# RNN input product and its evacuation re-blocked by column slice, with double-buffered xr_sliced

A Trainium2 kernel in raw Bass, reviewed for correctness before it was run.

## The reference

~~~python
import numpy as np
import jax
import jax.numpy as jnp
def _softmax(x, axis=-1):
    return jax.nn.softmax(x, axis=axis)
def _gelu(x):
    return jax.nn.gelu(x, approximate=True)
def _silu(x):
    return jax.nn.silu(x)
def _sigmoid(x):
    return jax.nn.sigmoid(x)
def _layernorm(x, axis=-1, eps=1e-05):
    m = jnp.mean(x, axis=axis, keepdims=True)
    v = jnp.var(x, axis=axis, keepdims=True)
    return (x - m) / jnp.sqrt(v + eps)
def _scatter_add(tgt, idx, src, axis=0):
    return tgt.at[idx].add(src)
def _segment_sum(src, seg, n):
    return jax.ops.segment_sum(src, seg, n)
kernel_name = 'mk_cond_resid_d2_seqx_r2_a05498'
def setup_inputs(seed: int=0):
    np.random.seed(seed)
    _w = jnp.asarray
    def _rec_inputs():
        import jax
        import jax.numpy as jnp
        _rk = jax.random.key(seed)
        x = -0.000125 + 0.9999 * jax.random.normal(jax.random.fold_in(_rk, 1), (32, 128, 512), jnp.float32)
        _lenS = 128 - jax.random.randint(jax.random.fold_in(_rk, 7), (32,), 0, max(1, 128 // 4) + 1, jnp.int32)
        _lenS2 = 128 - jax.random.randint(jax.random.fold_in(_rk, 8), (32,), 0, max(1, 128 // 4) + 1, jnp.int32)
        cond_1024 = -0.00493535 + 1.00056 * jax.random.normal(jax.random.fold_in(_rk, 11), (32, 512), jnp.float32)
        return (x, cond_1024)
    x, cond_1024 = _rec_inputs()
    def _L0_cond_setup():
        import jax, jax.numpy as jnp
        import numpy as np
        N, T, D, H = (64, 256, 512, 512)
        key = jax.random.key(seed)
        k1, k2, k3, k4 = jax.random.split(key, 4)
        x = jax.random.normal(k1, (N, T, D), dtype=jnp.float32)
        h0 = jax.random.normal(k2, (N, H), dtype=jnp.float32)
        Wx = jax.random.normal(k3, (D, H), dtype=jnp.float32) / np.sqrt(D)
        Wh = jax.random.normal(k4, (H, H), dtype=jnp.float32) / np.sqrt(H)
        b = jnp.zeros((H,), dtype=jnp.float32)
        return {'x': x, 'h0': h0, 'Wx': Wx, 'Wh': Wh, 'b': b}
    _L0_cond_all = _L0_cond_setup()
    _L0_cond_in = {k: v for k, v in _L0_cond_all.items() if k in ('Wx', 'Wh', 'b')}
    del _L0_cond_all
    def _L1_cond_setup():
        import jax, jax.numpy as jnp
        import numpy as np
        import math
        N, T, D, H = (64, 256, 512, 512)
        key = jax.random.key(seed)
        k1, k2, k3, k4 = jax.random.split(key, 4)
        x = jax.random.normal(k1, (N, T, D), dtype=jnp.float32)
        h0 = jax.random.normal(k2, (N, H), dtype=jnp.float32)
        Wx = jax.random.normal(k3, (D, 4 * H), dtype=jnp.float32) / math.sqrt(D)
        Wh = jax.random.normal(k4, (H, 4 * H), dtype=jnp.float32) / math.sqrt(H)
        b = jnp.zeros((4 * H,), dtype=jnp.float32)
        return {'x': x, 'h0': h0, 'Wx': Wx, 'Wh': Wh, 'b': b}
    _L1_cond_all = _L1_cond_setup()
    _L1_cond_in = {k: v for k, v in _L1_cond_all.items() if k in ('Wx', 'Wh', 'b')}
    del _L1_cond_all
    return {'x': x, 'cond_1024': cond_1024, 'L0_cond_Wx': _L0_cond_in['Wx'], 'L0_cond_Wh': _L0_cond_in['Wh'], 'L0_cond_b': _L0_cond_in['b'], 'L1_cond_Wx': _L1_cond_in['Wx'], 'L1_cond_Wh': _L1_cond_in['Wh'], 'L1_cond_b': _L1_cond_in['b']}
def reference(x, cond_1024, L0_cond_Wx, L0_cond_Wh, L0_cond_b, L1_cond_Wx, L1_cond_Wh, L1_cond_b):
    import jax
    import jax.numpy as jnp
    def _L0_cond_ref(x, h0, Wx, Wh, b):
        import jax, jax.numpy as jnp
        import numpy as np
        N, T, D, H = (64, 256, 512, 512)
        xW = jnp.einsum('ntd,dh->nth', x, Wx) + b
        xW_t = jnp.swapaxes(xW, 0, 1)
        def step(prev_h, xw):
            next_h = jnp.tanh(prev_h @ Wh + xw)
            return (next_h, next_h)
        _, h_t = jax.lax.scan(step, h0, xW_t)
        return jnp.swapaxes(h_t, 0, 1)
    def _L1_cond_ref(x, h0, Wx, Wh, b):
        import jax, jax.numpy as jnp
        import numpy as np
        import math
        N, T, D, H = (64, 256, 512, 512)
        Hdim = h0.shape[1]
        xW = jnp.einsum('ntd,dg->ntg', x, Wx) + b
        def step(carry, xw_t):
            prev_h, prev_c = carry
            a = xw_t + prev_h @ Wh
            i = jax.nn.sigmoid(a[:, :Hdim])
            f = jax.nn.sigmoid(a[:, Hdim:2 * Hdim])
            o = jax.nn.sigmoid(a[:, 2 * Hdim:3 * Hdim])
            g = jnp.tanh(a[:, 3 * Hdim:])
            next_c = f * prev_c + i * g
            next_h = o * jnp.tanh(next_c)
            return ((next_h, next_c), next_h)
        c0 = jnp.zeros_like(h0)
        _, hs = jax.lax.scan(step, (h0, c0), jnp.swapaxes(xW, 0, 1))
        return jnp.swapaxes(hs, 0, 1)
    x = x + _L0_cond_ref(x, cond_1024, L0_cond_Wx, L0_cond_Wh, L0_cond_b)
    x = x + _L1_cond_ref(x, cond_1024, L1_cond_Wx, L1_cond_Wh, L1_cond_b)
    return x
_drawn_inputs = setup_inputs
def setup_inputs(seed=0):
    import zlib
    import numpy as np
    out = dict(_drawn_inputs(seed))
    spreads = {'L0_cond_b': (0.0, 0.1), 'L1_cond_b': (0.0, 0.295)}
    factors = {}
    for name, (base, spread) in spreads.items():
        noise = np.random.default_rng([zlib.crc32(name.encode()), seed]).standard_normal(out[name].shape)
        drawn = base * np.exp(spread * noise) if base else spread * noise
        out[name] = jnp.asarray(drawn.astype(out[name].dtype))
    for name, factor in factors.items():
        out[name] = (out[name] * factor).astype(out[name].dtype)
    return out
~~~

## The kernel before

This version passed the check below.

~~~python
from contextlib import ExitStack
import concourse.bass as bass
from concourse import mybir
ALU = mybir.AluOpType
ACT = mybir.ActivationFunctionType
F32 = mybir.dt.float32
F32R = mybir.dt.float32r
P = 128
TG = 4
STAGES = 5
DMA = 16
def rnn_lstm_kernel(nc, x, h0, WxR, WhR, bR, WxL, WhL, bL, out):
    B, T, D = x.shape
    H = WhR.shape[0]
    J = H // P
    G = WhL.shape[1] // H
    GU = G * P
    NG = T // TG
    assert D == H and B * J == P and TG * B == P and J == TG and GU == 512
    ctx = ExitStack()
    with ctx:
        def sb(name, shape, dt=F32):
            return ctx.enter_context(nc.sbuf_tensor(name, shape, dt))
        def bank(name):
            return ctx.enter_context(nc.psum_tensor(name, [P, 512], F32))
        def sem(name):
            return ctx.enter_context(nc.semaphore(name))
        wxl_hi = sb("wxl_hi", [P, J, G * H], F32R)
        wxl_lo = sb("wxl_lo", [P, J, G * H], F32R)
        whl = sb("whl", [P, J, G * H])
        wxr_hi = sb("wxr_hi", [P, J, H], F32R)
        wxr_lo = sb("wxr_lo", [P, J, H], F32R)
        whr = sb("whr", [P, J, H])
        bias_l = sb("bias_l", [P, J, G, P])
        bias_r = sb("bias_r", [P, H])
        ident = sb("ident", [P, P])
        x_rows = sb("x_rows", [P, D])
        xT_hi = sb("xT_hi", [P, J, P], F32R)
        xT_lo = sb("xT_lo", [P, J, P], F32R)
        xT = sb("xT", [P, J, TG, B])
        yT = sb("yT", [P, J, TG, B])
        yT_hi = sb("yT_hi", [P, J, P], F32R)
        yT_lo = sb("yT_lo", [P, J, P], F32R)
        xr_sliced = sb("xr_sliced", [P, TG, P])
        xl_sliced = [sb("xl_sliced0", [P, TG, GU]), sb("xl_sliced1", [P, TG, GU])]
        x_sliced = sb("x_sliced", [P, TG, P])
        y_sliced = [sb("y_sliced0", [P, TG, P]), sb("y_sliced1", [P, TG, P])]
        result = sb("result", [P, TG, P])
        h0_sliced = sb("h0_sliced", [P, P])
        pre_r = sb("pre_r", [P, P])
        h_r = sb("h_r", [P, P])
        hT_r = sb("hT_r", [P, J, B])
        pre_l = sb("pre_l", [P, GU])
        gates = sb("gates", [P, GU])
        fc = sb("fc", [P, P])
        ig = sb("ig", [P, P])
        c = sb("c", [P, P])
        tanh_c = sb("tanh_c", [P, P])
        h_l = sb("h_l", [P, P])
        hT_l = sb("hT_l", [P, J, B])
        stage = xl_sliced
        ps_l = bank("ps_l")
        ps_r = bank("ps_r")
        ps_tr = bank("ps_tr")
        ps_tl = bank("ps_tl")
        ps_xt = bank("ps_xt")
        ps_xr = bank("ps_xr")
        ps_xl = [bank("ps_xl0"), bank("ps_xl1")]
        s_h0 = sem("h0_loaded")
        s_wxr = sem("wxr_loaded")
        s_whr = sem("whr_loaded")
        s_wxl = [sem("wxl_loaded0"), sem("wxl_loaded1")]
        s_whl = sem("whl_loaded")
        s_bias_r = sem("bias_r_loaded")
        s_bias_l = sem("bias_l_loaded")
        s_ident0 = sem("ident_zeroed")
        s_ident = sem("ident_ready")
        s_c0 = sem("c_zeroed")
        w_hi = sem("weights_high")
        w_split = sem("weights_split")
        x_rows_in = sem("x_rows_in")
        x_sliced_in = sem("x_sliced_in")
        x_T = sem("x_transposed")
        xT_high = sem("xT_high")
        xT_split = sem("xT_split")
        xT_whole = sem("xT_whole")
        xr_mm = sem("xr_product")
        xr_out = sem("xr_evacuated")
        rnn_mm = sem("rnn_product")
        rnn_pre = sem("rnn_preactivation")
        rnn_h = sem("rnn_h")
        rnn_T = sem("rnn_h_transposed")
        rnn_hT = sem("rnn_hT")
        y_done = sem("y_step")
        yT_done = sem("yT_step")
        yT_high = sem("yT_high")
        yT_split = sem("yT_split")
        xl_mm = sem("xl_product")
        xl_out = sem("xl_evacuated")
        lstm_mm = sem("lstm_product")
        lstm_pre = sem("lstm_preactivation")
        lstm_act = sem("lstm_activation")
        lstm_fc = sem("lstm_products_of_c")
        lstm_c = sem("lstm_c")
        lstm_h = sem("lstm_h")
        lstm_T = sem("lstm_h_transposed")
        lstm_hT = sem("lstm_hT")
        out_done = sem("out_step")
        stored = sem("out_stored")
        FIRST_FULL, LAST_FULL = STAGES, NG - 2
        def schedule(eng, step):
            for n in range(FIRST_FULL):
                step(n, n)
            assert (LAST_FULL + 1 - FIRST_FULL) % 2 == 0
            with eng.Fori(FIRST_FULL, LAST_FULL, 2) as n:
                step(n, FIRST_FULL)
                step(n + 1, FIRST_FULL + 1)
            for n in range(LAST_FULL + 1, NG + STAGES - 1):
                step(n, n)
        def works(at, stage_of):
            return 0 <= at - stage_of < NG
        def wait(eng, s, value):
            if not (isinstance(value, int) and value <= 0):
                eng.wait_ge(s, value)
        def sliced_dram(t, first):
            v = t.rearrange("b t (j u) -> j b t u", j=J)
            return [v[j, :, bass.ds(first, TG), :] for j in range(J)]
        block = ctx.enter_context(nc.Block())
        @block.sync
        def _(sp):
            def load_x_rows(group):
                src = x[:, bass.ds(group * TG, TG), :].rearrange("b t d -> t b d")
                sp.dma_start(x_rows[:, :], src).then_inc(x_rows_in, DMA)
            def load_x_sliced(group):
                for j, src in enumerate(sliced_dram(x, group * TG)):
                    sp.dma_start(x_sliced[j * B:(j + 1) * B, :, :], src).then_inc(x_sliced_in, DMA)
            def load_wxl(k):
                sp.dma_start(stage[(k + 1) % 2][:, :, :].rearrange("p a n -> p (a n)"),
                             WxL[k * P:(k + 1) * P, :]).then_inc(s_wxl[k % 2], DMA)
            def store(group):
                sp.wait_ge(out_done, TG * (group + 1))
                for j, dst in enumerate(sliced_dram(out, group * TG)):
                    sp.dma_start(dst, result[j * B:(j + 1) * B, :, :]).then_inc(stored, DMA)
            load_x_rows(0)
            for j in range(J):
                sp.dma_start(h0_sliced[j * B:(j + 1) * B, :], h0[:, j * P:(j + 1) * P]).then_inc(s_h0, DMA)
            sp.dma_start(stage[0][:, :, :], WxR.rearrange("(k p) n -> p k n", p=P)).then_inc(s_wxr, DMA)
            sp.dma_start(whr[:, :, :], WhR.rearrange("(k p) n -> p k n", p=P)).then_inc(s_whr, DMA)
            sp.dma_start(bias_r[:, :], bass.AP(tensor=bR.tensor, offset=0, ap=[[0, P], [1, H]])).then_inc(s_bias_r, DMA)
            for j in range(J):
                sp.dma_start(bias_l[:, j, :, :], bass.AP(tensor=bL.tensor, offset=j * P, ap=[[0, P], [H, G], [1, P]])
                             ).then_inc(s_bias_l, DMA)
            load_wxl(0)
            sp.wait_ge(w_split, 1)
            load_wxl(1)
            sp.dma_start(whl[:, :, :], WhL.rearrange("(k p) n -> p k n", p=P)).then_inc(s_whl, DMA)
            def body(n, at):
                if at == 2:
                    for k in (2, 3):
                        sp.wait_ge(w_split, k)
                        load_wxl(k)
                if works(at, 1):
                    wait(sp, y_done, (n - 1) * TG)
                    load_x_sliced(n - 1)
                if works(at, 4):
                    store(n - 4)
                if works(at + 1, 0):
                    sp.wait_ge(x_T, J * (n + 1))
                    load_x_rows(n + 1)
            schedule(sp, body)
            sp.wait_ge(stored, DMA * J * NG)
        def per_step(step):
            def body(n, at):
                for t in range(TG):
                    step(n, at, t)
            return body
        @block.gpsimd
        def _(pool):
            nc.gpsimd.memset(ident[:, :], 0.0).then_inc(s_ident0, 1)
            pool.wait_ge(s_ident0, 1)
            nc.gpsimd.affine_select(out=ident[:, :], in_=ident[:, :], compare_op=ALU.not_equal, fill=1.0, base=0,
                                    pattern=[[-1, P]], channel_multiplier=1).then_inc(s_ident, 1)
            def step(n, at, t):
                if works(at, 4):
                    s = (n - 4) * TG + t
                    if t == 0:
                        wait(pool, stored, DMA * J * (n - 4))
                    pool.wait_ge(lstm_h, s + 1)
                    nc.gpsimd.tensor_tensor(result[:, t, :], y_sliced[at % 2][:, t, :], h_l[:, :], ALU.add).then_inc(out_done, 1)
                if works(at, 2):
                    s = (n - 2) * TG + t
                    if t == 0:
                        pool.wait_ge(x_sliced_in, DMA * J * (n - 1))
                    if works(at, 4):
                        pool.wait_ge(out_done, (n - 4) * TG + t + 1)
                    pool.wait_ge(rnn_h, s + 1)
                    nc.gpsimd.tensor_tensor(y_sliced[at % 2][:, t, :], x_sliced[:, t, :], h_r[:, :], ALU.add).then_inc(y_done, 1)
                    if t == 0:
                        pool.wait_ge(xT_whole, n - 1)
                        wait(pool, yT_split, n - 2)
                    pool.wait_ge(rnn_hT, s + 2)
                    nc.gpsimd.tensor_tensor(yT[:, :, t, :], xT[:, :, t, :], hT_r[:, :, :], ALU.add).then_inc(yT_done, 1)
                if t == TG - 1:
                    if works(at, 1):
                        pool.wait_ge(xT_split, n)
                        if works(at, 2):
                            pool.wait_ge(yT_done, (n - 1) * TG)
                        nc.gpsimd.tensor_tensor(xT[:, :, :, :].rearrange("p k t b -> p (k t b)"),
                                                xT_hi[:, :, :].bitcast(F32).rearrange("p k m -> p (k m)"),
                                                xT_lo[:, :, :].bitcast(F32).rearrange("p k m -> p (k m)"),
                                                ALU.add).then_inc(xT_whole, 1)
            schedule(pool, per_step(step))
        @block.scalar
        def _(act):
            def split_high(loaded, value, src, dst):
                act.wait_ge(loaded, value)
                nc.scalar.activation(dst, src, ACT.Copy).then_inc(w_hi, 1)
            split_high(s_wxr, DMA, stage[0][:, :, :], wxr_hi[:, :, :])
            act.wait_ge(rnn_T, 1)
            nc.scalar.activation(hT_r[:, :, :].rearrange("p k b -> p (k b)"), ps_tr[:, 0:P], ACT.Copy).then_inc(rnn_hT, 1)
            def step(n, at, t):
                if works(at, 4):
                    s = (n - 4) * TG + t
                    act.wait_ge(lstm_pre, 2 * s + 1)
                    nc.scalar.activation(gates[:, 0:2 * P], pre_l[:, 0:2 * P], ACT.Sigmoid).then_inc(lstm_act, 1)
                    act.wait_ge(lstm_pre, 2 * s + 2)
                    nc.scalar.activation(gates[:, 3 * P:GU], pre_l[:, 3 * P:GU], ACT.Tanh).then_inc(lstm_act, 1)
                    nc.scalar.activation(gates[:, 2 * P:3 * P], pre_l[:, 2 * P:3 * P], ACT.Sigmoid).then_inc(lstm_act, 1)
                    act.wait_ge(lstm_c, s + 1)
                    nc.scalar.activation(tanh_c[:, :], c[:, :], ACT.Tanh).then_inc(lstm_act, 1)
                if works(at, 2):
                    s = (n - 2) * TG + t
                    act.wait_ge(rnn_pre, s + 1)
                    wait(act, y_done, s)
                    nc.scalar.activation(h_r[:, :], pre_r[:, :], ACT.Tanh).then_inc(rnn_h, 1)
                    act.wait_ge(rnn_T, s + 2)
                    wait(act, yT_done, s)
                    nc.scalar.activation(hT_r[:, :, :].rearrange("p k b -> p (k b)"), ps_tr[:, 0:P],
                                         ACT.Copy).then_inc(rnn_hT, 1)
                if at == 2:
                    split_high(s_wxl[t % 2], DMA * (t // 2 + 1), stage[(t + 1) % 2][:, :, :].rearrange("p a n -> p (a n)"),
                               wxl_hi[:, t, :])
                if t == TG - 1:
                    if works(at, 2):
                        act.wait_ge(yT_done, (n - 1) * TG)
                        if works(at, 3):
                            act.wait_ge(xl_mm, (n - 2) * J)
                        nc.scalar.activation(yT_hi[:, :, :].rearrange("p k m -> p (k m)"),
                                             yT[:, :, :, :].rearrange("p k t b -> p (k t b)"), ACT.Copy).then_inc(yT_high, 1)
                    if works(at, 0):
                        act.wait_ge(x_T, (n + 1) * J)
                        if works(at, 1):
                            act.wait_ge(xT_whole, n)
                        nc.scalar.activation(xT_hi[:, :, :].rearrange("p k m -> p (k m)"), ps_xt[:, :],
                                             ACT.Copy).then_inc(xT_high, 1)
            schedule(act, per_step(step))
        @block.vector
        def _(dve):
            nc.vector.memset(c[:, :], 0.0).then_inc(s_c0, 1)
            def split_low(src, high, dst):
                return nc.vector.tensor_tensor(dst, src, high.bitcast(F32), ALU.subtract)
            dve.wait_ge(w_hi, 1)
            split_low(stage[0][:, :, :], wxr_hi[:, :, :], wxr_lo[:, :, :]).then_inc(w_split, 1)
            dve.wait_ge(rnn_hT, 1)
            nc.vector.tensor_copy(hT_l[:, :, :], hT_r[:, :, :]).then_inc(lstm_hT, 1)
            dve.wait_ge(s_bias_r, DMA)
            dve.wait_ge(s_bias_l, DMA * J)
            def step(n, at, t):
                if works(at, 4):
                    s = (n - 4) * TG + t
                    if at == 4 and t == 0:
                        dve.wait_ge(s_c0, 1)
                    if t == 0:
                        dve.wait_ge(xl_out, J * (n - 3))
                    dve.wait_ge(lstm_mm, s + 1)
                    for half in (0, 1):
                        cols = slice(half * 2 * P, (half + 1) * 2 * P)
                        nc.vector.tensor_tensor(pre_l[:, cols], ps_l[:, cols], xl_sliced[at % 2][:, t, cols],
                                                ALU.add).then_inc(lstm_pre, 1)
                    dve.wait_ge(lstm_act, 4 * s + 1)
                    nc.vector.tensor_tensor(fc[:, :], gates[:, P:2 * P], c[:, :], ALU.mult).then_inc(lstm_fc, 1)
                    dve.wait_ge(lstm_act, 4 * s + 2)
                    nc.vector.tensor_tensor(ig[:, :], gates[:, 0:P], gates[:, 3 * P:GU], ALU.mult).then_inc(lstm_fc, 1)
                    dve.wait_ge(lstm_fc, 2 * s + 2)
                    nc.vector.tensor_tensor(c[:, :], fc[:, :], ig[:, :], ALU.add).then_inc(lstm_c, 1)
                if works(at, 2):
                    s = (n - 2) * TG + t
                    if t == 0:
                        dve.wait_ge(xr_out, n - 1)
                    dve.wait_ge(rnn_mm, s + 1)
                    nc.vector.tensor_tensor(pre_r[:, :], ps_r[:, 0:P], xr_sliced[:, t, :], ALU.add).then_inc(rnn_pre, 1)
                if works(at, 4):
                    s = (n - 4) * TG + t
                    dve.wait_ge(lstm_act, 4 * s + 4)
                    wait(dve, out_done, s)
                    nc.vector.tensor_tensor(h_l[:, :], gates[:, 2 * P:3 * P], tanh_c[:, :], ALU.mult).then_inc(lstm_h, 1)
                    dve.wait_ge(lstm_T, s + 1)
                    nc.vector.tensor_copy(hT_l[:, :, :].rearrange("p k b -> p (k b)"), ps_tl[:, 0:P]).then_inc(lstm_hT, 1)
                if works(at, 3):
                    dve.wait_ge(xl_mm, (n - 3) * J + t + 1)
                    for q in range(TG):
                        rows = slice(q * B, (q + 1) * B)
                        done = nc.vector.tensor_tensor(
                            xl_sliced[(at - 3) % 2][t * B:(t + 1) * B, q, :], ps_xl[t % 2][rows, :],
                            bias_l[rows, t, :, :].rearrange("p g u -> p (g u)"), ALU.add)
                    done.then_inc(xl_out, 1)
                if at == 2:
                    dve.wait_ge(w_hi, t + 2)
                    split_low(stage[(t + 1) % 2][:, :, :].rearrange("p a n -> p (a n)"), wxl_hi[:, t, :],
                              wxl_lo[:, t, :]).then_inc(w_split, 1)
                if t == TG - 1:
                    if works(at, 1):
                        dve.wait_ge(xr_mm, n)
                        for q in range(TG):
                            for j in range(J):
                                rows, cols = slice(q * B, (q + 1) * B), slice(j * P, (j + 1) * P)
                                done = nc.vector.tensor_tensor(xr_sliced[j * B:(j + 1) * B, q, :], ps_xr[rows, cols],
                                                               bias_r[rows, cols], ALU.add)
                        done.then_inc(xr_out, 1)
                    if works(at, 2):
                        dve.wait_ge(yT_high, n - 1)
                        split_low(yT[:, :, :, :].rearrange("p k t b -> p (k t b)"),
                                  yT_hi[:, :, :].rearrange("p k m -> p (k m)"),
                                  yT_lo[:, :, :].rearrange("p k m -> p (k m)")).then_inc(yT_split, 1)
                    if works(at, 0):
                        dve.wait_ge(xT_high, n + 1)
                        split_low(ps_xt[:, :], xT_hi[:, :, :].rearrange("p k m -> p (k m)"),
                                  xT_lo[:, :, :].rearrange("p k m -> p (k m)")).then_inc(xT_split, 1)
            schedule(dve, per_step(step))
        @block.tensor
        def _(pe):
            def recurrent(ps, hT, w, cols):
                for k in range(J):
                    for j in range(J):
                        last = nc.tensor.matmul(ps[j * B:(j + 1) * B, 0:cols], hT[:, k, :], w(k, j),
                                                start=(k == 0), stop=(k == J - 1))
                return last
            def whr_slice(k, j):
                return whr[:, k, j * P:(j + 1) * P]
            def whl_slice(k, j):
                return whl[:, k, :].rearrange("p (g j u) -> p j g u", j=J, u=P)[:, j, :, :]
            def wxl_slice(w, k, j):
                return w[:, k, :].rearrange("p (g j u) -> p j g u", j=J, u=P)[:, j, :, :]
            def input_product(ps, hi, lo, w_high, w_low, k):
                nc.tensor.matmul(ps[:, :], hi, w_high, start=(k == 0), stop=False)
                nc.tensor.matmul(ps[:, :], lo, w_high, start=False, stop=False)
                return nc.tensor.matmul(ps[:, :], hi, w_low, start=False, stop=(k == J - 1))
            pe.wait_ge(s_ident, 1)
            pe.wait_ge(s_h0, DMA * J)
            nc.tensor.transpose(ps_tr[:, 0:P], h0_sliced[:, :], ident[:, :]).then_inc(rnn_T, 1)
            def step(n, at, t):
                if works(at, 4):
                    s = (n - 4) * TG + t
                    if at == 4 and t == 0:
                        pe.wait_ge(s_whl, DMA)
                    pe.wait_ge(lstm_hT, s + 1)
                    recurrent(ps_l, hT_l, whl_slice, GU).then_inc(lstm_mm, 1)
                if works(at, 2):
                    s = (n - 2) * TG + t
                    if at == 2 and t == 0:
                        pe.wait_ge(s_whr, DMA)
                    pe.wait_ge(rnn_hT, s + 1)
                    recurrent(ps_r, hT_r, whr_slice, P).then_inc(rnn_mm, 1)
                if works(at, 3):
                    if at == 3 and t == 0:
                        pe.wait_ge(w_split, 1 + J)
                    if t == 0:
                        pe.wait_ge(yT_split, n - 2)
                    if at > 3 or t >= 2:
                        pe.wait_ge(xl_out, (n - 3) * J + t - 1)
                    for k in (0, 1):
                        input_product(ps_xl[t % 2], yT_hi[:, k, :], yT_lo[:, k, :],
                                      wxl_slice(wxl_hi, k, t), wxl_slice(wxl_lo, k, t), k)
                if works(at, 2):
                    pe.wait_ge(rnn_h, s + 1)
                    nc.tensor.transpose(ps_tr[:, 0:P], h_r[:, :], ident[:, :]).then_inc(rnn_T, 1)
                if works(at, 3):
                    for k in (2, 3):
                        last = input_product(ps_xl[t % 2], yT_hi[:, k, :], yT_lo[:, k, :],
                                             wxl_slice(wxl_hi, k, t), wxl_slice(wxl_lo, k, t), k)
                    last.then_inc(xl_mm, 1)
                if works(at, 4):
                    pe.wait_ge(lstm_h, (n - 4) * TG + t + 1)
                    nc.tensor.transpose(ps_tl[:, 0:P], h_l[:, :], ident[:, :]).then_inc(lstm_T, 1)
                if works(at, 1):
                    if at == 1 and t == 0:
                        pe.wait_ge(w_split, 1)
                    if t == 0:
                        pe.wait_ge(xT_split, n)
                        wait(pe, xr_out, n - 1)
                    last = input_product(ps_xr, xT_hi[:, t, :], xT_lo[:, t, :], wxr_hi[:, t, :], wxr_lo[:, t, :], t)
                    if t == TG - 1:
                        last.then_inc(xr_mm, 1)
                if works(at, 0):
                    if t == 0:
                        pe.wait_ge(x_rows_in, DMA * (n + 1))
                        wait(pe, xT_split, n)
                    nc.tensor.transpose(ps_xt[:, t * P:(t + 1) * P], x_rows[:, t * P:(t + 1) * P], ident[:, :]
                                        ).then_inc(x_T, 1)
            schedule(pe, per_step(step))
_INS = ["x", "cond_1024", "L0_cond_Wx", "L0_cond_Wh", "L0_cond_b", "L1_cond_Wx", "L1_cond_Wh", "L1_cond_b"]
def kernel(**inputs):
    import numpy as np
    import concourse.bacc as bacc
    from concourse.bass_utils import run_bass_kernel_spmd
    nc = bacc.Bacc("TRN2", target_bir_lowering=False, num_devices=1)
    arrays, args = {}, []
    for name in _INS:
        a = np.ascontiguousarray(inputs[name])
        arrays[f"in_{name}"] = a
        args.append(nc.dram_tensor(f"in_{name}", a.shape, mybir.dt.from_np(a.dtype), kind="ExternalInput").ap())
    shape = inputs["x"].shape
    out = nc.dram_tensor("out_0", shape, F32, kind="ExternalOutput").ap()
    rnn_lstm_kernel(nc, *args, out)
    r = run_bass_kernel_spmd(nc, [arrays], core_ids=[0])
    return r.results[0]["out_0"]
~~~

## The change

The RNN input product was spread over a group's four steps by contraction block and evacuated in one burst of sixteen vector ops at the last step. The new version computes one finished 128-column slice of `ps_xr` per step, contracting over all four k blocks, and evacuates that slice with four vector ops in the same step. This takes the burst off the vector engine's critical path between groups. `xr_sliced` becomes two buffers, because the next group's slices are now written while the current group's are still being read.

~~~diff
--- before.py
+++ after.py
@@ -40,9 +40,9 @@
         xT = sb("xT", [P, J, TG, B])
         yT = sb("yT", [P, J, TG, B])
         yT_hi = sb("yT_hi", [P, J, P], F32R)
         yT_lo = sb("yT_lo", [P, J, P], F32R)
-        xr_sliced = sb("xr_sliced", [P, TG, P])
+        xr_sliced = [sb("xr_sliced0", [P, TG, P]), sb("xr_sliced1", [P, TG, P])]
         xl_sliced = [sb("xl_sliced0", [P, TG, GU]), sb("xl_sliced1", [P, TG, GU])]
         x_sliced = sb("x_sliced", [P, TG, P])
         y_sliced = [sb("y_sliced0", [P, TG, P]), sb("y_sliced1", [P, TG, P])]
         result = sb("result", [P, TG, P])
@@ -285,11 +285,11 @@
                     nc.vector.tensor_tensor(c[:, :], fc[:, :], ig[:, :], ALU.add).then_inc(lstm_c, 1)
                 if works(at, 2):
                     s = (n - 2) * TG + t
                     if t == 0:
-                        dve.wait_ge(xr_out, n - 1)
+                        dve.wait_ge(xr_out, J * (n - 1))
                     dve.wait_ge(rnn_mm, s + 1)
-                    nc.vector.tensor_tensor(pre_r[:, :], ps_r[:, 0:P], xr_sliced[:, t, :], ALU.add).then_inc(rnn_pre, 1)
+                    nc.vector.tensor_tensor(pre_r[:, :], ps_r[:, 0:P], xr_sliced[at % 2][:, t, :], ALU.add).then_inc(rnn_pre, 1)
                 if works(at, 4):
                     s = (n - 4) * TG + t
                     dve.wait_ge(lstm_act, 4 * s + 4)
                     wait(dve, out_done, s)
@@ -303,21 +303,21 @@
                         done = nc.vector.tensor_tensor(
                             xl_sliced[(at - 3) % 2][t * B:(t + 1) * B, q, :], ps_xl[t % 2][rows, :],
                             bias_l[rows, t, :, :].rearrange("p g u -> p (g u)"), ALU.add)
                     done.then_inc(xl_out, 1)
+                if works(at, 1):
+                    dve.wait_ge(xr_mm, (n - 1) * J + t + 1)
+                    for q in range(TG):
+                        rows = slice(q * B, (q + 1) * B)
+                        done = nc.vector.tensor_tensor(
+                            xr_sliced[(at - 1) % 2][t * B:(t + 1) * B, q, :], ps_xr[rows, t * P:(t + 1) * P],
+                            bias_r[rows, t * P:(t + 1) * P], ALU.add)
+                    done.then_inc(xr_out, 1)
                 if at == 2:
                     dve.wait_ge(w_hi, t + 2)
                     split_low(stage[(t + 1) % 2][:, :, :].rearrange("p a n -> p (a n)"), wxl_hi[:, t, :],
                               wxl_lo[:, t, :]).then_inc(w_split, 1)
                 if t == TG - 1:
-                    if works(at, 1):
-                        dve.wait_ge(xr_mm, n)
-                        for q in range(TG):
-                            for j in range(J):
-                                rows, cols = slice(q * B, (q + 1) * B), slice(j * P, (j + 1) * P)
-                                done = nc.vector.tensor_tensor(xr_sliced[j * B:(j + 1) * B, q, :], ps_xr[rows, cols],
-                                                               bias_r[rows, cols], ALU.add)
-                        done.then_inc(xr_out, 1)
                     if works(at, 2):
                         dve.wait_ge(yT_high, n - 1)
                         split_low(yT[:, :, :, :].rearrange("p k t b -> p (k t b)"),
                                   yT_hi[:, :, :].rearrange("p k m -> p (k m)"),
@@ -341,11 +341,11 @@
                 return whl[:, k, :].rearrange("p (g j u) -> p j g u", j=J, u=P)[:, j, :, :]
             def wxl_slice(w, k, j):
                 return w[:, k, :].rearrange("p (g j u) -> p j g u", j=J, u=P)[:, j, :, :]
             def input_product(ps, hi, lo, w_high, w_low, k):
-                nc.tensor.matmul(ps[:, :], hi, w_high, start=(k == 0), stop=False)
-                nc.tensor.matmul(ps[:, :], lo, w_high, start=False, stop=False)
-                return nc.tensor.matmul(ps[:, :], hi, w_low, start=False, stop=(k == J - 1))
+                nc.tensor.matmul(ps, hi, w_high, start=(k == 0), stop=False)
+                nc.tensor.matmul(ps, lo, w_high, start=False, stop=False)
+                return nc.tensor.matmul(ps, hi, w_low, start=False, stop=(k == J - 1))
             pe.wait_ge(s_ident, 1)
             pe.wait_ge(s_h0, DMA * J)
             nc.tensor.transpose(ps_tr[:, 0:P], h0_sliced[:, :], ident[:, :]).then_inc(rnn_T, 1)
             def step(n, at, t):
@@ -368,16 +368,16 @@
                         pe.wait_ge(yT_split, n - 2)
                     if at > 3 or t >= 2:
                         pe.wait_ge(xl_out, (n - 3) * J + t - 1)
                     for k in (0, 1):
-                        input_product(ps_xl[t % 2], yT_hi[:, k, :], yT_lo[:, k, :],
+                        input_product(ps_xl[t % 2][:, :], yT_hi[:, k, :], yT_lo[:, k, :],
                                       wxl_slice(wxl_hi, k, t), wxl_slice(wxl_lo, k, t), k)
                 if works(at, 2):
                     pe.wait_ge(rnn_h, s + 1)
                     nc.tensor.transpose(ps_tr[:, 0:P], h_r[:, :], ident[:, :]).then_inc(rnn_T, 1)
                 if works(at, 3):
                     for k in (2, 3):
-                        last = input_product(ps_xl[t % 2], yT_hi[:, k, :], yT_lo[:, k, :],
+                        last = input_product(ps_xl[t % 2][:, :], yT_hi[:, k, :], yT_lo[:, k, :],
                                              wxl_slice(wxl_hi, k, t), wxl_slice(wxl_lo, k, t), k)
                     last.then_inc(xl_mm, 1)
                 if works(at, 4):
                     pe.wait_ge(lstm_h, (n - 4) * TG + t + 1)
@@ -386,12 +386,14 @@
                     if at == 1 and t == 0:
                         pe.wait_ge(w_split, 1)
                     if t == 0:
                         pe.wait_ge(xT_split, n)
-                        wait(pe, xr_out, n - 1)
-                    last = input_product(ps_xr, xT_hi[:, t, :], xT_lo[:, t, :], wxr_hi[:, t, :], wxr_lo[:, t, :], t)
-                    if t == TG - 1:
-                        last.then_inc(xr_mm, 1)
+                    wait(pe, xr_out, (n - 1) * J + t)
+                    for k in range(J):
+                        cols = slice(t * P, (t + 1) * P)
+                        last = input_product(ps_xr[:, cols], xT_hi[:, k, :], xT_lo[:, k, :],
+                                             wxr_hi[:, k, cols], wxr_lo[:, k, cols], k)
+                    last.then_inc(xr_mm, 1)
                 if works(at, 0):
                     if t == 0:
                         pe.wait_ge(x_rows_in, DMA * (n + 1))
                         wait(pe, xT_split, n)
~~~

## The check

The check is the build for the chip, then a run in the instruction-level simulator with its race detector on. The run must end, and the outputs must be finite and agree with the reference within bounds. The ways it can end:

A. it passes
B. a data race: two accesses to the same memory (SBUF, PSUM or DRAM) that nothing orders, a PSUM bank conflict among them
C. a semaphore race: a wait that different increments can meet, or an increment or clear that is not ordered with a wait and can change what the wait sees
D. deadlock or hang: instructions wait on each other for ever, whether the build finds the cycle, the simulator stops, or the run times out
E. NaN or inf turns up in an output or on the way
F. wrong values: finite, but they differ from the reference by more than the check allows
G. a read of memory that was never written or still holds another tile's data, or an access out of bounds
H. the build refuses the kernel: no space, an operand or instruction that the hardware rules do not allow, or a check of the builder such as low-precision accumulation
I. the chip stops the program with an error

## The review, before the run

**PSUM bank `ps_xr` (PE writes, DVE reads).** This place deserves the least trust, because one bank is now filled and drained in four pieces.
- PE waits `wait(pe, xr_out, (n - 1) * J + t)` before slice t. DVE waits `xr_mm >= (n - 1) * J + t + 1` before reading it.
- For n=1 the PE waits are 0 (skipped), 1, 2, 3 and the DVE waits are 1, 2, 3, 4. For n=2 the PE waits are 4..7 and the DVE waits 5..8.
- PE therefore never writes the bank while DVE still has an older slice to read, so there is no bank conflict.
- `start=(k == 0)` on slice t clears the written bits of the whole bank, as the Trainium skill's page "PSUM — Partial Sum Buffer" states. The other slices' groups are already closed and evacuated. The twelve matmuls of a slice run back to back, so no open group loses its bits.

**Counts.** `xr_mm` and `xr_out` each rise by one per step t, that is J per group and 128 in all. Each has one incrementing engine. The reader's wait became `J * (n - 1)`, which is exactly the completion of group n-2. At n=33 it asks for 128, the final count. No use of the old per-group counts remains.

**`xr_sliced` double buffer.** Group g is written at step g+1 into `(at - 1) % 2` = g%2 and read at step g+2 from `at % 2` = g%2. In the loop, `at` is 5 or 6 while n starts at 5 with stride 2, so the parities agree. The buffer's previous reader is group g-2 at step g, earlier on the same engine. It is also ordered through `rnn_pre`, ACT, PE and then `xr_mm`. A single buffer would have failed here.

**`xT_hi` / `xT_lo` lifetime.** PE now reads all four k blocks at every t, up to t=3.
- ACT overwrites `xT_hi` only after `x_T >= (n + 1) * J`. The last such increment is PE's t=3 transpose, issued after the t=3 product.
- DVE overwrites `xT_lo` only after `xT_high`, so it follows the same chain.
- The first read at t=0 waits on `xT_split`, which covers all k.

**Deadlock.**
- In step t, PE's product needs the DVE evacuation of t-1. DVE's evacuation of t needs PE's product of t.
- Whatever PE needs from DVE earlier in t is work that precedes the evacuation, such as `lstm_h`, `rnn_pre` through `rnn_h`, and the previous `xl_out`.
- At `at == 2` the evacuation stands before `split_low`. It waits for `xr_mm` 5..8, and PE's product there needs no `w_split` beyond 1. ACT's `split_high` does not depend on that evacuation within the same t.
- In the drain, `at` = 32 still runs stage 1 with `xT_split >= 32`, which step 31 supplies.

**Layout.** Row q*B+b of `ps_xr` is time q, batch b. Columns t*P..(t+1)*P go to partitions t*B.., slot q, with the bias taken from the same columns. This is the old mapping with j renamed t. Moving operand `wxr_hi[:, k, cols]` and output `ps_xr[:, cols]` are both 128 wide.

**Operands.** Each evacuation has one PSUM and one SBUF input, within the skill's one-PSUM-input rule for VectorE. Its quadrant-crossing output has the same form as the existing `xl_sliced` evacuation. The `input_product` callers for `ps_xl` now pass `[:, :]`, so that path is unchanged.

**Space.** Summing the SBUF tensors gives about 179.5 KiB per partition before and 181.5 KiB after. That fits the roughly 208 KiB the skill's SBUF page calls usable.

**Numerics.** The three hi/lo terms and the k order are unchanged for each output element. No unwritten bytes are read, since each q and t pair fills its own region before `J * (n - 1)` is met.

**Remaining doubt.** There could be an unstated builder rule on narrower float32r matmuls, or pressure from the extra register-valued waits in the loop. The latter has close precedents in the passing code.

A 0.92, B 0.02, C 0.01, D 0.015, E 0.005, F 0.01, G 0.005, H 0.01, I 0.005.

Forecast: A

## The result

The version passed the check.

## Which parts matter

Each of these was run through the same check:

- the change without its part at lines 345 to 347 (from `nc.tensor.matmul(ps[:, :], hi, w_high, start=(k == 0), stop=False)`) of the kernel before: passed the check

## Why

**Bank `ps_xr`.** PE fills it and DVE drains it, one 128-column slice at a time.
- PE holds slice t behind `wait(pe, xr_out, (n - 1) * J + t)`. DVE holds its read behind `dve.wait_ge(xr_mm, (n - 1) * J + t + 1)`.
- For n=1 PE waits for nothing, 1, 2, 3, and DVE for 1, 2, 3, 4. For n=2 these are 4 to 7 and 5 to 8. The two engines alternate on the bank.
- PE's own order protects the written bits, since the twelve matmuls of a slice are issued back to back. The Trainium skill's page "PSUM — Partial Sum Buffer" says a first matmul clears them for the whole bank over the quadrants it writes. Slice t's `start=(k == 0)` comes only after slice t-1 is complete and evacuated, and the data is left in place.

A small slip here would be keeping the old `wait(pe, xr_out, n - 1)`. At n=1 the value is 0 and `wait` emits nothing. No later stage runs there to hold PE back, so the product at t=1 could write the bank while DVE reads slice 0. That is a race (not run).

**Counts.** `xr_mm` and `xr_out` now rise by one per step, four per group, 128 over 32 groups. The reader's wait was scaled to match: `dve.wait_ge(xr_out, J * (n - 1))`. Its last use, n=33, asks for 128. Left at `n - 1`, it would at n=2 be met by the first of four evacuations. The evacuations at t=0 to 2 would still be ordered before the read through PE's waits on `xr_out` and then `rnn_mm`. Between the writes of the evacuation at t=3 and the read, only DVE's program order would stand (not run, and what the race detector would say is not shown).

**`xr_sliced`.** Group g is written at step g+1 into `xr_sliced[(at - 1) % 2]` and read at step g+2 from `xr_sliced[at % 2]`. Both indices are g%2, in the loop too, where `at` is 5 or 6 and n starts at 5 with stride 2.
- With one buffer, the evacuation at t=0 would overwrite slots q=1 to 3 of partitions 0 to 31. The current group reads those at t=1 to 3, so the values would be wrong (not run).
- The buffer's older readers belong to group g-2 and finish at step g. They are ordered before the new writes through `rnn_pre`, `rnn_h`, PE and `xr_mm`.

**`xT_hi` and `xT_lo`.** PE now reads all four k blocks at every t, so both must live until the product at t=3. ACT overwrites `xT_hi` only after `act.wait_ge(x_T, (n + 1) * J)`. The last of those increments is PE's transpose at t=3, issued after that product. DVE overwrites `xT_lo` only after `xT_high`.

**No cycle.** In code order within step t, DVE runs `pre_r`, then `h_l`, then the evacuation. PE runs the recurrent products and transposes, then the input product. What PE needs from DVE before its product stands ahead of DVE's evacuation of slice t, or in an earlier step. DVE's evacuation waits for PE's product, and that product's own waits are for the evacuation of the slice before, at t=0 for `xT_split` from the step before, and once for the first `w_split`.

**Layout.** Partitions `t * B` onward, slot q, take rows `q * B` onward and columns `t * P` onward. This is the old mapping with j renamed t. Each output element keeps its k order and its three hi/lo terms.

**The run with a part left out.** With `ps[:, :]` kept inside `input_product`, the check still passed. Its callers now pass a slice, and slicing that fully again names the same region. That edit is therefore neither needed nor harmful.

**Not settled.** No run left out the second buffer, the scaled waits or the per-step evacuation. Whether each is necessary can be judged here by reading alone, and for the reader's scaled wait on `xr_out` the reading leaves it open. No timing is shown, so whether the change is faster is open.

## On a chip

No chip run is shown. The skill's PSUM page says a bank shared at the wrong moment raises an error and can return wrong data, and that written bits persist between kernels; the code's alternating waits and `start=(k == 0)` answer both, by reading only. Speed and the error of the hi/lo split on silicon are supported by nothing shown.

## The review in hindsight

The forecast was right. The deciding step was writing the two wait sequences for `ps_xr` side by side: PE at nothing, 1, 2, 3 and DVE at 1, 2, 3, 4, continuing at 4 to 7 and 5 to 8. That closed the bank race. The clearing of written bits was closed by the remark that the twelve matmuls of a slice run back to back.

Following `xT_hi` through `x_T` to the transpose at t=3 mattered as well, because the change lengthens the life of that buffer's blocks 0 to 2 without touching the lines that guard it.

The statement that the `ps_xl` path is unchanged agrees with the run that left out the edit in `input_product`. One sentence was left bare: "A single buffer would have failed here." The reason is that one evacuation writes all four time slots of a partition block while three of them are still to be read. The conclusion is sound by reading.

## What to carry to other kernels

When a burst of work becomes per-step work, rescale every wait on its semaphores and write out the first two groups in numbers, including the first trip, where a wait for 0 is skipped. When pieces of one PSUM bank that share quadrants are filled in turn, each with its own `start`, check that all matmuls of one piece are issued before the next piece's first, since by the skill's PSUM page that first matmul clears the written bits of the whole bank over its quadrants. Check as well that no other engine reads the bank in those quadrants while PE writes it, even at other columns. When the loop order over the contraction changes, check again how long the operands must live, even where their guards were not edited.
